# A change to a kernel

A Trainium2 kernel in raw Bass. Each change is traced through the code before it is run; then its result is given, and at the end why.

## The inputs

From the reference program:

~~~python
kernel_name = 'mk_hybrid_d1_jaxref_r8_55ced4'
~~~

The reference program's inputs, by name, type and shape:

~~~text
L0_attn_a_x: float32 [8, 256, 256]
L0_attn_a_nu_log: float32 [32]
L0_attn_a_theta_log: float32 [32]
L0_attn_a_B_re: float32 [32, 256]
L0_attn_a_B_im: float32 [32, 256]
L0_attn_a_C_re: float32 [256, 32]
L0_attn_a_C_im: float32 [256, 32]
L0_attn_a_D: float32 [256]
L0_attn_b_Wq: float32 [256, 256]
L0_attn_b_bq: float32 [256]
L0_attn_b_Wk: float32 [256, 256]
L0_attn_b_bk: float32 [256]
L0_attn_b_Wv: float32 [256, 256]
L0_attn_b_bv: float32 [256]
L0_attn_b_Wo: float32 [256, 256]
L0_attn_b_bo: float32 [256]
L0_ffn_W_up: float32 [1024, 256]
L0_ffn_W_gate: float32 [1024, 256]
L0_ffn_W_down: float32 [256, 1024]
~~~

## The kernel

This version passes the check below. Parts that the changes do not touch are left out, as marked.

~~~python
import concourse.bass as bass
from concourse import mybir
from contextlib import ExitStack
def hybrid_block_kernel(nc, x, nu, theta, b_maps, c_maps, dvec,
                        wq, bq, wk, bk, wv, bv, wo, bo, w_up, w_gate, w_down, out):
    F32, F16, BF16, I32 = mybir.dt.float32, mybir.dt.float16, mybir.dt.bfloat16, mybir.dt.int32
    ALU, ACT, AX = mybir.AluOpType, mybir.ActivationFunctionType, mybir.AxisListType
    P = 128
    B, T, D = x.shape
    TT = T // P
    KD = D // P
    FE = w_up.shape[1]
    NE = FE // P
    H = 16
# ... lines 15 to 17 left out
    HG = 4
    NG = H // HG
# ... lines 20 to 29 left out
    Q_PART = (0, 1, 2, 0, 0, 1)
    K_PART = (0, 1, 0, 1, 2, 0)
    NORM_SCALE = (1.0, UP, 1.0, UP)
    ctx = ExitStack()
    with ctx:
        def sb(name, shape, dt):
            return ctx.enter_context(nc.sbuf_tensor(name, shape, dt))
        def sem(name):
            return ctx.enter_context(nc.semaphore(name))
        wu_q = sb("wu_q", [P, KD, FE], F16)
        wg_q = sb("wg_q", [P, KD, FE], F16)
        wd_q = sb("wd_q", [P, NE, D], F16)
# ... lines 42 to 44 left out
        wo_s = sb("wo_s", [P, KD, D], F32)
# ... lines 46 to 70 left out
        k_down = sb("k_down", [P, 2], F32)
# ... lines 72 to 77 left out
        xin = sb("xin", [P, TT, D], F32)
        x1 = sb("x1", [P, TT, D], F32)
        x2 = sb("x2", [P, TT, D], F32)
        x2b = sb("x2b", [P, TT, D], F32)
        x3 = sb("x3", [P, TT, D], F32)
        x4 = sb("x4", [P, TT, D], F32)
        xd = sb("xd", [P, TT, D], F32)
        h = [sb(f"h{n}", [P, TT, D], F32) for n in range(4)]
        stats = sb("stats", [P, 4, TT, 6], F32)
        mv = sb("mv", [P, 4, TT, 2], F32)
        vs = sb("vs", [P, 4, TT], F32)
        rstd = sb("rstd", [P, 4, TT], F32)
        hT = {n: sb(f"h{n}T", [P, KD, T], F32) for n in (0, 2)}
        hT_hi = {n: sb(f"h{n}T_hi", [P, KD, T], F16) for n in (1, 3)}
        hT_lo = {n: sb(f"h{n}T_lo", [P, KD, T], F16) for n in (1, 3)}
        rec = sb("rec", [P, 4, T], F32)
# ... lines 94 to 96 left out
        hid = sb("hid", [P, 2, 2, T], F32)
        hid_hi = sb("hid_hi", [P, NE, T], F16)
        hid_lo = sb("hid_lo", [P, NE, T], F16)
# ... lines 100 to 104 left out
        v_s = sb("v_s", [P, TT, H, 2 * HD], F32)
        nmax = sb("nmax", [P, TT, H], F32)
        nmax_r = sb("nmax_r", [P, TT, H], F32)
        nmax_p = sb("nmax_p", [P, TT, 3, H], BF16)
# ... lines 109 to 111 left out
        rsum = sb("rsum", [P, TT, H], F32)
        o = sb("o", [P, TT, D], F32)
        oT = sb("oT", [P, KD, T], F32)
        absw = [absw0[:, :], pexp[:, :, :].rearrange("p a s -> p (a s)")[:, 0:KD * FE],
                q_even[:, :, :].rearrange("p h t -> p (h t)").bitcast(F32)]
        signs = [sign0[:, :], uT[:, :, :].rearrange("p a t -> p (a t)").bitcast(F16),
                 parts[:, :, :, :].rearrange("p a m t -> p (a m t)")[:, 0:KD * FE].bitcast(F16)]
        q_st, k_st = ([even, w_f[m][:, :].bitcast(BF16).rearrange("p (h t) -> p h t", h=H)]
                      for m, even in enumerate((q_even, k_even)))
        ffn_ps = [ctx.enter_context(nc.psum_tensor(f"ffn_ps{n}", [P, 2, T], F32)) for n in range(3)]
        att_ps = ctx.enter_context(nc.psum_tensor("att_ps", [P, 3, 512], F32))
# ... lines 123 to 128 stand in the diff
        s_wf = [sem(f"ffn_weight{m}_in") for m in range(3)]
        s_const = sem("constants_ready")
        s_abs = sem("weight_abs_sums")
        s_tot = sem("weight_totals")
        s_sgn = [sem(f"ffn_weight{m}_signs") for m in range(3)]
        s_quant = [sem(f"ffn_weight{m}_quantised") for m in range(3)]
# ... lines 135 to 150 left out
        s_st0 = [sem(f"stats{n}_ready") for n in range(4)]
        s_mv = [sem(f"moments{n}_ready") for n in range(4)]
# ... lines 153 to 156 left out
        s_hi = [sem(f"norm{n}T_copied") for n in range(4)]
# ... lines 158 to 165 left out
        s_ug = [sem(f"up_gate{f}_done") for f in range(2)]
        s_th = [sem(f"tanh{f}_done") for f in range(2)]
        s_up1 = [sem(f"gated_up{f}_ready") for f in range(2)]
        s_hid = [sem(f"hidden{f}_ready") for f in range(2)]
        s_hhi = [sem(f"hidden{f}_high_ready") for f in range(2)]
        s_hlo = [sem(f"hidden{f}_low_ready") for f in range(2)]
        s_dn = [sem(f"down{f}_done") for f in range(2)]
# ... lines 173 to 191 left out
        s_ut = sem("heads_turned")
        s_rs = sem("row_sums_inverted")
        s_on = sem("heads_normalised")
        s_ot = sem("attention_turned_back")
        s_oT = sem("attention_ready")
        s_xbo = sem("bias_added")
# ... lines 198 to 203 stand in the diff
            (bu_w[:, :, :, :], b_maps.rearrange("(k p) m n -> p k m n", p=P)),
            (c_w[:, :], c_maps),
            (d_b[:, :], dvec.partition_broadcast(P)),
        ]
        att_weights = [
            (bq_c[:, :], bq), (bk_c[:, :], bk),
# ... lines 210 to 213 left out
            (wo_s[:, :, :], wo.rearrange("(k p) o -> p k o", p=P)),
        ]
        def settled(eng):
            eng.nop(nofuse=True)
        block = ctx.enter_context(nc.Block())
        @block.sync
        def _(sp):
            x_v = x.rearrange("b (t p) d -> b p t d", p=P)
            o_v = out.rearrange("b (t p) d -> b p t d", p=P)
            sp.dma_start(nu_c[:, :], nu).then_inc(s_nu, 16)
            sp.dma_start(th_c[:, :], theta).then_inc(s_nu, 16)
            sp.dma_start(xin[:, :, :], x_v[0]).then_inc(s_x, 16)
            for dst, src in maps:
                sp.dma_start(dst, src).then_inc(s_maps, 16)
            for m, w in enumerate((w_up, w_gate, w_down)):
                sp.dma_start(w_f[m][:, :].rearrange("p (k e) -> p k e", e=w.shape[1]),
                             w.rearrange("(k p) e -> p k e", p=P)).then_inc(s_wf[m], 16)
            for dst, src in att_weights:
                sp.dma_start(dst, src).then_inc(s_w, 16)
            def load_x(q):
                sp.wait_ge(s_xd, q * TT)
                sp.wait_ge(s_h[0], q)
                sp.dma_start(xin[:, :, :], x_v[q]).then_inc(s_x, 16)
            def stack(odd, m, a):
                part = (Q_PART, K_PART)[m]
                for c in range(len(part)):
                    if part[c] == a:
                        rows = (q_st, k_st)[m][odd][c * HD:(c + 1) * HD].rearrange("i (g k) t -> i g (k t)", g=HT)
                        src = parts[:, a, m * KD:(m + 1) * KD, :].rearrange("p k t -> p (k t)")
                        sp.dma_start(rows, src).then_inc(s_st, 16)
            def first_stacks():
                sp.wait_ge(s_down_q, 2)
                for m in range(2):
                    for a in range(3):
                        sp.wait_ge(s_first, m * 4 + (1, 3, 4)[a])
                        stack(0, m, a)
            def stacks(q, odd):
                for a, ready in enumerate((s_p0, s_p1, s_p2)):
                    sp.wait_ge(ready, q)
                    for m in range(2):
                        stack(odd, m, a)
            def max_rows(q, odd):
                sp.wait_ge(s_ms, q + 1)
                for a in range(3):
                    sp.dma_start(q_st[odd][CR + a:CR + a + 1], nmax_t[a * H:(a + 1) * H]).then_inc(s_mr, 16)
            def store(q):
                sp.wait_ge(s_res[1], q + 1)
                sp.dma_start(o_v[q], x4[:, :, :]).then_inc(s_out, 16)
            def first_trip():
                load_x(2)
                sp.wait_ge(s_ones, 1)
                sp.wait_ge(s_quant[1], NE // 2)
                sp.dma_start(k_st[1][CR:CR + 3], k_even[CR:CR + 3]).then_inc(s_odd, 16)
# ... lines 267 to 271 left out
            def trip(b, odd, load=True):
                if load:
                    load_x(b + 3)
                max_rows(b, odd)
                sp.wait_ge(s_lt, b * N2)
                settled(sp)
                stacks(b + 1, 1 - odd)
                store(b - 1)
                sp.wait_ge(s_out, b * 16)
                settled(sp)
            def last_trip(b, odd):
                max_rows(b, odd)
                store(b - 1)
                sp.wait_ge(s_out, b * 16)
            load_x(1)
            first_trip()
            second_trip()
            with nc.sync.Fori(1, B - 4, 2) as b:
                trip(b, 1)
                trip(b + 1, 0)
# ... lines 292 to 299 stand in the diff
            n = [0]
            def link(ins):
                n[0] += 1
                ins.then_inc(s_pprep, 1)
                pool.wait_ge(s_pprep, n[0])
            g.iota(steps_i[:, :], pattern=[[1, T]], base=0, channel_multiplier=0)
# ... lines 306 to 311 left out
            def norm_rstd(n_, q):
                pool.wait_ge(s_mv[n_], q + 1)
                settled(pool)
                g.tensor_scalar(vs[:, n_], mv[:, n_, :, 1], LN_EPS, NORM_SCALE[n_] ** -2,
                                ALU.add, ALU.mult).then_inc(s_vs[n_], 1)
                pool.wait_ge(s_vs[n_], q + 1)
                g.tensor_tensor(rstd[:, n_], vs[:, n_], expo[:, 0:1].to_broadcast([P, TT]),
                                ALU.pow).then_inc(s_rstd[n_], 1)
            def skip(q, apart=False):
                pool.wait_ge(s_h[0], q + 1)
                for t in range(TT):
                    g.tensor_tensor(xd[:, t], h[0][:, t], d_b[:, :], ALU.mult).then_inc(s_dh, 1)
                if apart:
                    pool.wait_ge(s_rec, q * 2 + 2)
                for t in range(TT):
                    pool.wait_ge(s_dh, q * TT + t + 1)
                    g.tensor_tensor(xd[:, t], xd[:, t], xin[:, t], ALU.add).then_inc(s_xd, 1)
            def hidden_low(f, q, u):
                pool.wait_ge(s_hhi[f], q * (NE // 2) + u + 1)
                g.tensor_tensor(hid_lo[:, 2 * u:2 * u + 2], hid[:, u % 2], hid_hi[:, 2 * u:2 * u + 2],
                                ALU.subtract).then_inc(s_hlo[f], 1)
            def quantise_down(u):
# ... lines 334 to 336 left out
                mag, sgn_w = (t.rearrange("p (k e) -> p k e", e=D)[:, at] for t in (absw[2], signs[2]))
                g.tensor_scalar(mag, mag, whalf[:, 2:3], None, ALU.is_gt).then_inc(s_over, 1)
                pool.wait_ge(s_over, u - 1)
                g.tensor_tensor(wd_q[:, at], mag, sgn_w, ALU.mult).then_inc(s_down_q, 1)
            def add_bias(q, first):
# ... lines 342 to 344 left out
                for t in range(TT):
                    ins = g.tensor_tensor(x2b[:, t], x2[:, t], bo_b[:, :], ALU.add)
                ins.then_inc(s_xbo, 1)
            def mask(q, k):
                v = pexp[:, k % 2]
                for m, blocks in enumerate((v[:, 0:HG * T].rearrange("p (h q) -> p h q", h=HG)[:, :, 0:P],
                                            v[:, HG * T:SLOT].rearrange("p (h q) -> p h q", h=HG))):
                    pool.wait_ge(s_exp, q * N2 + 2 * k + m + 1)
                    settled(pool)
# ... lines 354 to 381 left out
            def second_trip():
                add_bias(0, first=True)
                for u in range(1, NE // 2):
# ... lines 385 to 395 left out
            def trip(b, rec=True, load=True):
# ... lines 397 to 402 left out
                if rec:
# ... lines 404 to 416 left out
                if rec:
# ... lines 418 to 429 left out
            first_trip()
            second_trip()
            with nc.gpsimd.Fori(1, B - 3) as b:
                trip(b)
            trip(B - 3, load=False)
# ... lines 435 to 449 stand in the diff
                    act.wait_ge(s_up1[f], q * (NE // 2) + u - 1)
                a.activation(th[:, u % 2], ffn_ps[2 * u % 3][:, :], ACT.Tanh,
                             scale=k_tanh[:, 0:1]).then_inc(s_th[f], 1)
            def high(f, q, u):
                act.wait_ge(s_hid[f], q * (NE // 2) + u + 1)
                a.copy(hid_hi[:, 2 * u:2 * u + 2], hid[:, u % 2]).then_inc(s_hhi[f], 1)
            def swiglu(f, q, us):
                for u in us:
                    tanh(f, q, u)
                    if u:
                        high(f, q, u - 1)
            def biased(q, m):
                act.wait_ge(s_qk, q * 2 + m + 1)
                for t in range(KD):
                    ins = a.activation(qk[:, m * KD + t], att_ps[:, m, t * T:(t + 1) * T], ACT.Identity,
                                       bias=(bq4, bk_c)[m][:, t:t + 1], scale=(HD ** -0.5, 1.0)[m])
                ins.then_inc(s_qkb, 1)
            def max_turned(q):
                act.wait_ge(s_mt, q + 1)
                a.copy(nmax_t[:, :], att_side[0:3 * H, 0:P].bitcast(BF16)).then_inc(s_ms, 1)
            def exp(q, k):
                if k >= 2:
                    act.wait_ge(s_pv, q * NG + k - 1)
                for m, (c0, c1, src) in enumerate((
                        (0, HG * T, att_ps[:, 0:2, :].rearrange("p a b -> p (a b)")),
                        (HG * T, SLOT, att_ps[:, 2, :]))):
                    act.wait_ge(s_lt, q * N2 + 2 * k + m + 1)
                    a.activation(pexp[:, k % 2, c0:c1], src, ACT.Exp).then_inc(s_exp, 1)
            def copy_heads(q, half):
                act.wait_ge(s_pv, q * NG + 2 * half + 2)
                a.copy(uT[:, half], att_side[:, :]).then_inc(s_uc, 1)
            def copy_oT(q):
                act.wait_ge(s_ot, q + 1)
                a.copy(oT[:, :, :], att_ps[:, 2, :].rearrange("p (k t) -> p k t", k=KD)).then_inc(s_oT, 1)
# ... lines 484 to 490 left out
            copy_hT(0, 0)
# ... lines 492 to 507 left out
            copy_hT(1, 0)
# ... lines 509 to 512 left out
            def first_trip():
# ... lines 514 to 529 left out
                copy_hT(1, 1)
                biased(0, 1)
                tanh(0, 1, 0)
                tanh(0, 1, 1)
                high(0, 1, 0)
            def second_trip():
                copy_hT(0, 2)
                swiglu(0, 1, (2, 3))
                high(0, 1, 3)
                copy_hT(2, 1)
                max_turned(0)
                biased(1, 0)
                copy_hT(1, 2)
                biased(1, 1)
                exp(0, 0)
                exp(0, 1)
                tanh(0, 2, 0)
                exp(0, 2)
                copy_heads(0, 0)
                exp(0, 3)
                tanh(0, 2, 1)
                copy_heads(0, 1)
                high(0, 2, 0)
                copy_oT(0)
            def trip(b, rec=True):
                if rec:
                    copy_hT(0, b + 2)
                tanh(0, b + 1, 2)
                high(0, b + 1, 1)
                tanh(0, b + 1, 3)
                copy_hT(3, b - 1)
                high(0, b + 1, 2)
                high(0, b + 1, 3)
                act.wait_ge(s_dn[0], b + 2)
                tanh(1, b - 1, 0)
                copy_hT(2, b + 1)
                tanh(1, b - 1, 1)
                max_turned(b)
                biased(b + 1, 0)
                high(1, b - 1, 0)
                biased(b + 1, 1)
                if rec:
                    copy_hT(1, b + 2)
                exp(b, 0)
                tanh(1, b - 1, 2)
                high(1, b - 1, 1)
                exp(b, 1)
                tanh(1, b - 1, 3)
                exp(b, 2)
                high(1, b - 1, 2)
                copy_heads(b, 0)
                exp(b, 3)
                high(1, b - 1, 3)
                if rec:
                    tanh(0, b + 2, 0)
                copy_heads(b, 1)
                copy_oT(b)
                if rec:
                    tanh(0, b + 2, 1)
                    act.wait_ge(s_dn[1], b)
                    high(0, b + 2, 0)
# ... lines 591 to 610 stand in the diff
            with nc.scalar.Fori(1, B - 2) as b:
# ... lines 612 to 618 stand in the diff
        def _(dve):
            v = nc.vector
            n = [0]
            def link(ins):
                n[0] += 1
                ins.then_inc(s_prep, 1)
                dve.wait_ge(s_prep, n[0])
            def moments(m, q, src):
                for t in range(TT):
                    ins = v.bn_stats(stats[:, m, t], src[:, t])
                ins.then_inc(s_st0[m], 1)
                dve.wait_ge(s_st0[m], q + 1)
                settled(dve)
                for t in range(TT):
                    ins = v.bn_aggr(mv[:, m, t], stats[:, m, t])
                ins.then_inc(s_mv[m], 1)
            def normalise(m, q, src):
                dve.wait_ge(s_rstd[m], q + 1)
                for t in range(TT):
# ... lines 638 to 646 stand in the diff
                v.scalar_tensor_tensor(rec[:, 0], att_side[:, 0:T], col[:, 5:6], cos_t[:, :], ALU.mult, ALU.mult)
                v.scalar_tensor_tensor(rec[:, 1], att_side[:, T:2 * T], col[:, 12:13], sin_t[:, :], ALU.mult,
                                       ALU.mult).then_inc(s_rot, 1)
                dve.wait_ge(s_rot, q * 2 + 1)
                v.tensor_tensor(rec[:, 2], rec[:, 0], rec[:, 1], ALU.add).then_inc(s_rot, 1)
                dve.wait_ge(s_rot, q * 2 + 2)
                v.tensor_tensor_scan(rec[:, 3], decay[:, :], rec[:, 2], 0.0, ALU.mult, ALU.add).then_inc(s_rec, 1)
                dve.wait_ge(s_rec, q * 2 + 1)
                v.tensor_tensor(rec_o[:, :], rec[:, 3], rot_out[:, :], ALU.mult).then_inc(s_rec, 1)
            def residual1(q):
                dve.wait_ge(s_xd, q * TT + TT)
                dve.wait_ge(s_y, q + 1)
                v.tensor_tensor(x1[:, :, :].rearrange("p t d -> p (t d)"), att_side[:, :],
                                xd[:, :, :].rearrange("p t d -> p (t d)"), ALU.add).then_inc(s_x1, 1)
                dve.wait_ge(s_x1, q + 1)
            def hidden(f, q, ks):
                for k in ks:
                    u = k // 2
                    if k % 2 == 0:
                        dve.wait_ge(s_th[f], q * (NE // 2) + u + 1)
                        if u >= 2:
                            dve.wait_ge(s_hlo[f], q * (NE // 2) + u - 1)
                        v.scalar_tensor_tensor(up1[:, u % 2], th[:, u % 2], 1.0, ffn_ps[k % 3][:, :],
                                               ALU.add, ALU.mult).then_inc(s_up1[f], 1)
                    else:
                        dve.wait_ge(s_ug[f], q * NE + k + 1)
                        dve.wait_ge(s_up1[f], q * (NE // 2) + u + 1)
                        v.scalar_tensor_tensor(hid[:, u % 2], up1[:, u % 2], KHID, ffn_ps[k % 3][:, :],
                                               ALU.mult, ALU.mult).then_inc(s_hid[f], 1)
            def ffn_residual(f, q, src, dst):
                dve.wait_ge(s_dn[f], q + 1)
                v.scalar_tensor_tensor(dst[:, :, :].rearrange("p t d -> p (t d)"), ffn_side[:, :], k_down[:, 1:2],
                                       src[:, :, :].rearrange("p t d -> p (t d)"),
                                       ALU.mult, ALU.add).then_inc(s_res[f], 1)
            def take_v(q):
                dve.wait_ge(s_v, q + 1)
                for t in range(TT):
                    ins = v.tensor_tensor(v_s[:, t, :, 0:HD],
                                          att_ps[:, 2, t * D:(t + 1) * D].rearrange("p (h d) -> p h d", h=H),
                                          bv_b[:, :].rearrange("p (h d) -> p h d", h=H), ALU.add)
                ins.then_inc(s_vr, 1)
            def first_parts(m):
# ... lines 689 to 692 left out
                v.tensor_tensor(qk_r[:, ts, :], qk[:, ts, :], parts[:, 0, ts], ALU.subtract).then_inc(s_first, 1)
# ... lines 694 to 696 left out
                v.tensor_tensor(parts[:, 2, ts], qk_r[:, ts, :], parts[:, 1, ts], ALU.subtract).then_inc(s_first, 1)
# ... lines 698 to 703 left out
            def rest1(q):
                dve.wait_ge(s_p0, q)
                v.tensor_tensor(qk_r[:, :, :], qk[:, :, :], parts[:, 0], ALU.subtract).then_inc(s_r1, 1)
            def part2(q):
                dve.wait_ge(s_p1, q)
                v.tensor_tensor(parts[:, 2], qk_r[:, :, :], parts[:, 1], ALU.subtract).then_inc(s_p2, 1)
            def row_max(q, g):
                hs = slice(g * HG, (g + 1) * HG)
                dve.wait_ge(s_s, q * N2 + 2 * g + 1)
                v.tensor_reduce(nmax[:, 1, hs], att_ps[:, 0:2, :].rearrange("p a (h k) -> p (a h) k", k=T), AX.X,
                                ALU.max, negate=True).then_inc(s_max, 1)
                dve.wait_ge(s_s, q * N2 + 2 * g + 2)
                v.tensor_reduce(nmax[:, 0, hs], att_ps[:, 2, :].rearrange("p (h k) -> p h k", k=P), AX.X,
                                ALU.max, negate=True).then_inc(s_max, 1)
            def max_parts(q):
# ... lines 719 to 721 left out
                v.tensor_tensor(nmax_r[:, :, :], nmax[:, :, :], nmax_p[:, :, 0], ALU.subtract).then_inc(s_mp, 1)
# ... lines 723 to 725 left out
                v.tensor_tensor(nmax_p[:, :, 2], nmax_r[:, :, :], nmax_p[:, :, 1], ALU.subtract).then_inc(s_mp, 1)
# ... lines 727 to 736 left out
            def residual3(q, dst):
                dve.wait_ge(s_wo, q + 1)
                dve.wait_ge(s_xbo, q + 1)
                v.tensor_tensor(dst[:, :, :].rearrange("p t d -> p (t d)"), att_side[:, :],
                                x2b[:, :, :].rearrange("p t d -> p (t d)"), ALU.add).then_inc(s_x3, 1)
                dve.wait_ge(s_x3, q + 1)
# ... lines 743 to 748 left out
            v.tensor_scalar(col[:, 2:3], col[:, 0:1], -1.0, -1.0, ALU.mult, ALU.add).then_inc(s_mag, 1)
# ... lines 750 to 754 left out
            v.tensor_scalar(col[:, 4:5], col[:, 11:12], 1.0, 0.0, ALU.add, ALU.max).then_inc(s_omg, 1)
# ... lines 756 to 766 left out
            v.tensor_tensor(turn[:, 0], turn[:, 1], turn[:, 2], ALU.subtract).then_inc(s_phase, 1)
# ... lines 768 to 770 left out
            v.tensor_tensor(turn[:, 1], turn[:, 1], turn[:, 2], ALU.subtract).then_inc(s_phase, 1)
# ... lines 772 to 782 left out
            def quantise(m, us):
                for u in us:
# ... lines 785 to 792 left out
                    v.scalar_tensor_tensor(out, mag, whalf[:, m:m + 1], sgn_w, ALU.is_gt,
                                           ALU.mult).then_inc(s_quant[m], 1)
            recurrence(0)
            threshold(0)
            v.tensor_scalar(k_tanh[:, :], wscale[:, 0:1], 0.5 / UP, None, ALU.mult).then_inc(s_tab, 1)
# ... lines 798 to 809 left out
            v.tensor_scalar(whalf[:, 2:3], wscale[:, 2:3], 0.5, None, ALU.mult).then_inc(s_half, 1)
# ... lines 811 to 840 left out
            def second_trip():
# ... lines 842 to 846 left out
                dve.wait_ge(s_xbo, 1)
# ... lines 848 to 863 left out
                hidden(0, 2, (0,))
                normalise(0, 3, xin)
                hidden(0, 2, (1, 2))
                dve.wait_ge(s_pv, NG)
# ... lines 868 to 870 left out
                hidden(0, 2, (3,))
                residual3(0, x3)
            def trip(b, rec=True, load=True):
                moments(3, b - 1, x3)
                row_max(b, 0)
                normalise(3, b - 1, x3)
                hidden(0, b + 1, (4,))
                row_max(b, 1)
                hidden(0, b + 1, (5,))
                low(3, b - 1)
                hidden(0, b + 1, (6, 7))
                row_max(b, 2)
                if rec:
                    recurrence(b + 2)
                dve.wait_ge(s_xbo, b + 1)
                ffn_residual(0, b + 1, x1, x2)
                dve.wait_ge(s_res[0], b + 2)
                moments(2, b + 1, x2)
                normalise(2, b + 1, x2)
                row_max(b, 3)
                max_parts(b)
                if rec:
                    residual1(b + 2)
                hidden(1, b - 1, (0,))
                if rec:
                    moments(1, b + 2, x1)
                hidden(1, b - 1, (1,))
                if rec:
                    normalise(1, b + 2, x1)
                hidden(1, b - 1, (2, 3))
                part0(b + 1)
                if rec:
                    low(1, b + 2)
                hidden(1, b - 1, (4,))
                rest1(b + 1)
                hidden(1, b - 1, (5,))
                part1(b + 1)
                if load:
                    dve.wait_ge(s_x, b * 16 + 64)
                    moments(0, b + 3, xin)
                hidden(1, b - 1, (6,))
                part2(b + 1)
                hidden(1, b - 1, (7,))
                if rec:
                    dve.wait_ge(s_hlo[1], b * (NE // 2) - 1)
                    hidden(0, b + 2, (0,))
                dve.wait_ge(s_pv, b * NG + NG)
                take_v(b + 1)
                normalise_heads(b, 0)
                normalise_heads(b, 1)
                if load:
                    normalise(0, b + 3, xin)
                if rec:
                    hidden(0, b + 2, (1,))
                    dve.wait_ge(s_hlo[1], b * (NE // 2))
# ... lines 926 to 949 stand in the diff
            second_trip()
            with nc.vector.Fori(1, B - 3) as b:
                trip(b)
# ... lines 953 to 970 stand in the diff
                pe.wait_ge(s_hi[0], q + 1)
                for m in range(2):
                    for c in range(KD):
                        ins = t_.matmul(att_side[:, m * T:(m + 1) * T], bu_w[:, c, m], hT[0][:, c],
                                        start=(c == 0), stop=(c == KD - 1))
                ins.then_inc(s_bu, 1)
            def output_map(q):
                pe.wait_ge(s_rec, q * 2 + 2)
                for t in range(TT):
                    ins = t_.matmul(att_side[:, t * D:(t + 1) * D], rec_o[:, t * P:(t + 1) * P], c_w[:, :],
                                    start=True, stop=True)
                ins.then_inc(s_y, 1)
            def up_gate(f, q, ks, fresh=False):
                m = 2 * f + 1
                if ks[0] == 0:
                    pe.wait_ge(s_hi[m], q + 1)
                    pe.wait_ge(s_lo[m], q + 1)
                for k in ks:
                    u, j = k // 2, k % 2
                    if fresh:
                        pe.wait_ge(s_quant[j], u + 1)
                    if k >= 3 and j:
                        pe.wait_ge(s_up1[f], q * (NE // 2) + u)
                    elif k >= 3:
                        pe.wait_ge(s_hid[f], q * (NE // 2) + u - 1)
                    for e in (2 * u, 2 * u + 1):
                        for c in range(KD):
                            for part, src in enumerate((hT_hi[m], hT_lo[m])):
                                ins = t_.matmul(ffn_ps[k % 3][:, e % 2], (wu_q, wg_q)[j][:, c, e * P:(e + 1) * P],
                                                src[:, c], start=(c == 0 and part == 0),
                                                stop=(c == KD - 1 and part == 1))
                    ins.then_inc(s_ug[f], 1)
            def down(f, q, t, fresh=False):
                for e in range(NE):
                    if fresh and e < NE // 2:
                        pe.wait_ge(s_quant[2], e // 2 + 1)
                    elif fresh:
                        pe.wait_ge(s_down_q, e // 2 - 1)
                    if t == 0 and e in (0, NE - 2):
                        pe.wait_ge(s_hlo[f], q * (NE // 2) + NE // 2 - (e == 0))
                    for part, src in enumerate((hid_hi, hid_lo)):
                        ins = t_.matmul(ffn_side[:, t * D:(t + 1) * D], src[:, e, t * P:(t + 1) * P], wd_q[:, e],
                                        start=(e == 0 and part == 0), stop=(e == NE - 1 and part == 1))
                if t == TT - 1:
                    ins.then_inc(s_dn[f], 1)
            def project(q, m):
                pe.wait_ge(s_hi[2], q + 1)
                for t in range(KD):
                    for c in range(KD):
                        ins = t_.matmul(att_ps[:, m, t * T:(t + 1) * T], (wq_s, wk_s)[m][:, c, t * P:(t + 1) * P],
                                        hT[2][:, c], start=(c == 0), stop=(c == KD - 1))
                ins.then_inc(s_qk, 1)
            def project_v(q):
                for t in range(TT):
                    for c in range(KD):
                        ins = t_.matmul(att_ps[:, 2, t * D:(t + 1) * D], hT[2][:, c, t * P:(t + 1) * P],
                                        wv_s[:, c], start=(c == 0), stop=(c == KD - 1))
                ins.then_inc(s_v, 1)
            def scores(q, g, odd):
                if g == 0:
                    pe.wait_ge(s_st, q * ST + ST)
                    pe.wait_ge(s_vr, q + 1)
                else:
                    pe.wait_ge(s_max, q * N2 + 2 * g - 1)
                m2 = causal[:, :].unsqueeze(1).to_broadcast([P, 2, P])
                for j in range(HG // 2):
                    t_.matmul(att_ps[:, j, :].rearrange("p (h k) -> p h k", h=2)[:, :, P:T], ident_b[:, :], m2,
                              start=True, stop=False, skip_group_check=True)
                    for hh in range(2):
                        hd = g * HG + 2 * j + hh
                        ins = t_.matmul(att_ps[:, j, hh * T:(hh + 1) * T], q_st[odd][0:CR, hd, P:T], k_st[odd][0:CR, hd],
                                        start=False, stop=(hh == 1), skip_group_check=True)
                ins.then_inc(s_s, 1)
                if g:
                    pe.wait_ge(s_max, q * N2 + 2 * g)
                m4 = causal[:, :].unsqueeze(1).to_broadcast([P, HG, P])
                t_.matmul(att_ps[:, 2, :].rearrange("p (h k) -> p h k", h=HG), ident_b[:, :], m4,
                          start=True, stop=False, skip_group_check=True)
                for hh in range(HG):
                    hd = g * HG + hh
                    ins = t_.matmul(att_ps[:, 2, hh * P:(hh + 1) * P], q_st[odd][0:CR, hd, 0:P],
                                    k_st[odd][0:CR, hd, 0:P],
                                    start=False, stop=(hh == HG - 1), skip_group_check=True)
                ins.then_inc(s_s, 1)
# ... lines 1055 to 1061 left out
            def logits_t(q, g, odd):
                if g == 0:
                    pe.wait_ge(s_mr, q * 48 + 48)
                    pe.wait_ge(s_max, q * N2 + N2)
                else:
                    pe.wait_ge(s_exp, q * N2 + 2 * g - 1)
                for hh in range(HG):
                    hd = g * HG + hh
                    ins = t_.matmul(att_ps[:, hh // 2, (hh % 2) * T:(hh % 2 + 1) * T], k_st[odd][0:CR + 3, hd, 0:P],
                                    q_st[odd][0:CR + 3, hd], start=True, stop=True)
                ins.then_inc(s_lt, 1)
                if g:
                    pe.wait_ge(s_exp, q * N2 + 2 * g)
                for hh in range(HG):
                    hd = g * HG + hh
                    ins = t_.matmul(att_ps[:, 2, hh * P:(hh + 1) * P], k_st[odd][0:CR + 3, hd, P:T],
                                    q_st[odd][0:CR + 3, hd, P:T], start=True, stop=True)
                ins.then_inc(s_lt, 1)
            def weigh_v(q, g):
                pe.wait_ge(s_msk, q * N2 + 2 * g + 1)
                if g == 2:
                    pe.wait_ge(s_uc, q * 2 + 1)
                c0 = (g % 2) * T
                for hh in range(HG):
                    t_.matmul(att_side[32 * hh:32 * hh + 32, c0:c0 + T], v_s[:, 0, g * HG + hh],
                              pexp[:, g % 2, hh * T:(hh + 1) * T], start=True, stop=False, skip_group_check=True)
                pe.wait_ge(s_msk, q * N2 + 2 * g + 2)
                for hh in range(HG):
                    ins = t_.matmul(att_side[32 * hh:32 * hh + 32, c0 + P:c0 + T], v_s[:, 1, g * HG + hh],
                                    pexp[:, g % 2, HG * T + hh * P:HG * T + (hh + 1) * P],
                                    start=False, stop=True, skip_group_check=True)
                ins.then_inc(s_pv, 1)
# ... lines 1094 to 1109 left out
            def project_out(q):
                pe.wait_ge(s_oT, q + 1)
                for t in range(TT):
                    for c in range(KD):
                        ins = t_.matmul(att_side[:, t * D:(t + 1) * D], oT[:, c, t * P:(t + 1) * P], wo_s[:, c],
                                        start=(c == 0), stop=(c == KD - 1))
                ins.then_inc(s_wo, 1)
# ... lines 1117 to 1121 left out
            def total(m):
                pe.wait_ge(s_abs, m + 1)
                t_.matmul(att_ps[:, m, 0:1], ones[:, :], wsum[:, m:m + 1], start=True, stop=True).then_inc(s_tot, 1)
# ... lines 1125 to 1146 left out
            def second_trip():
# ... lines 1148 to 1180 left out
                up_gate(0, 2, (3,))
                pe.wait_ge(s_vr, 2)
                turn_back(0)
                project_out(0)
            def trip(b, odd, rec=True):
                pe.wait_ge(s_x3, b)
                if rec:
                    transpose_norm(0, b + 2)
                scores(b, 0, odd)
                up_gate(0, b + 1, (4, 5))
                scores(b, 1, odd)
                up_gate(0, b + 1, (6,))
                transpose_norm(3, b - 1)
                up_gate(0, b + 1, (7,))
                if rec:
                    input_maps(b + 2)
                scores(b, 2, odd)
                pe.wait_ge(s_hi[3], b)
                pe.wait_ge(s_lo[3], b)
                down(0, b + 1, 0)
                down(0, b + 1, 1)
                up_gate(1, b - 1, (0,))
                scores(b, 3, odd)
                up_gate(1, b - 1, (1, 2))
                transpose_norm(2, b + 1)
                if rec:
# ... lines 1207 to 1209 left out
                if rec:
# ... lines 1211 to 1213 left out
                up_gate(1, b - 1, (3, 4))
                if rec:
                    pe.wait_ge(s_hi[2], b + 2)
                    transpose_norm(1, b + 2)
                pe.wait_ge(s_qkb, b * 2 + 4)
                logits_t(b, 0, odd)
                up_gate(1, b - 1, (5,))
                logits_t(b, 1, odd)
                up_gate(1, b - 1, (6,))
                weigh_v(b, 0)
                logits_t(b, 2, odd)
                up_gate(1, b - 1, (7,))
                weigh_v(b, 1)
                logits_t(b, 3, odd)
                if rec:
                    pe.wait_ge(s_up1[1], b * (NE // 2))
                    up_gate(0, b + 2, (0,))
                weigh_v(b, 2)
                weigh_v(b, 3)
# ... lines 1233 to 1236 left out
                if rec:
                    pe.wait_ge(s_hid[1], b * (NE // 2))
                    up_gate(0, b + 2, (1,))
                down(1, b - 1, 0)
                pe.wait_ge(s_vr, b + 2)
                turn_back(b)
# ... lines 1243 to 1272 stand in the diff
            pe.wait_ge(s_ones, 1)
            second_trip()
            pe.wait_ge(s_odd, 16)
            with nc.tensor.Fori(1, B - 4, 2) as b:
                trip(b, 1)
                trip(b + 1, 0)
# ... lines 1279 to 1289 stand in the diff
    from concourse.bass_utils import run_bass_kernel_spmd
    a = {k.replace("L0_attn_a_", "a_").replace("L0_attn_b_", "b_").replace("L0_ffn_", "f_"): np.asarray(v)
         for k, v in inputs.items()}
    heads = lambda w: w.reshape(8, 2, 16, 256).transpose(3, 1, 2, 0).reshape(256, 256)
    bias = lambda b: b.reshape(8, 2, 16).transpose(2, 0, 1).reshape(128, 2)
    b_re, b_im, c_re, c_im = (a[k].T for k in ("a_B_re", "a_B_im", "a_C_re", "a_C_im"))
# ... lines 1296 to 1315 left out
~~~

## The check

Each version is built for the chip and then run in the instruction-level simulator with its race detector on. The run must end, and the outputs must be finite and agree with the reference within bounds. A version can fail by a data race, a semaphore race, a deadlock, NaN or inf, wrong values, a read of memory that it has not written, or a refusal by the build. The simulator fills memory that was never written with NaN and refuses most reads of bytes that still belong to an earlier tile. The race detector takes semaphore waits and drains, with what follows from them, as order. Queue order serves between TensorE's matmuls and transposes, except in the row-tile case below; on another engine it does not order a compute instruction's write after an earlier compute instruction's read, whatever the distance. It also counts as data races, when nothing orders them, two engines on one PSUM bank and 32-partition quadrant, reads included; two matmuls from different row tiles of one tiling mode into one bank and quadrant; and two Pool instructions in which different Q7 cores both read or both write the same 16 partitions, the cores being counted from each operand's start partition. A wait on an engine's compute instruction covers its earlier compute instructions. Most reads of SBUF or PSUM bytes last written under another tensor's name are refused, padding included.

## Change 1, to the kernel above

~~~diff
--- before.py
+++ after.py
@@ -123,6 +123,8 @@
         att_side = ctx.enter_context(nc.psum_tensor("att_side", [P, 512], F32))
         ffn_side = ctx.enter_context(nc.psum_tensor("ffn_side", [P, 512], F32))
         side = [att_side, ffn_side, ffn_side, ffn_side]
+        last_wo = (att_side[:, 0:D], att_ps[:, 1, 0:D])
+        last_down = (ffn_side[:, 0:D], att_ps[:, 0, 0:D])
         s_nu = sem("nu_theta_in")
         s_maps = sem("recurrence_maps_in")
         s_w = sem("attention_weights_in")
@@ -198,6 +200,10 @@
         s_wo = sem("wo_done")
         s_x3 = sem("x3_ready")
         s_out = sem("out_written")
+        s_wo_half = sem("last_wo_halves_done")
+        s_last = sem("last_norm_steps")
+        s_dn_half = sem("last_down_halves_done")
+        s_res_half = sem("last_residual_halves_ready")
         N2 = 2 * NG
         ST = 16 * (len(Q_PART) + len(K_PART))
         maps = [
@@ -292,8 +298,10 @@
             trip(B - 3, 1, load=False)
             trip(B - 2, 0, load=False)
             last_trip(B - 1, 1)
-            store(B - 1)
-            sp.wait_ge(s_out, B * 16)
+            for t in range(TT):
+                sp.wait_ge(s_res_half, t + 1)
+                sp.dma_start(o_v[B - 1][:, t], x4[:, t]).then_inc(s_out, 16)
+            sp.wait_ge(s_out, (B + 1) * 16)
         @block.gpsimd
         def _(pool):
             g = nc.gpsimd
@@ -435,15 +443,16 @@
             trip(B - 2, load=False, rec=False)
             last_trip(B - 1)
             norm_rstd(3, B - 1)
-            for u in range(NE // 2):
+            for u in range(NE // 2 - 1):
                 hidden_low(1, B - 1, u)
         @block.scalar
         def _(act):
             a = nc.scalar
-            def copy_hT(n, q):
+            def copy_hT(n, q, src=None):
                 act.wait_ge(s_tr[n], q + 1)
                 dst = hT[n] if n in hT else hT_hi[n]
-                a.copy(dst[:, :, :], side[n][:, :].rearrange("p (k t) -> p k t", k=KD)).then_inc(s_hi[n], 1)
+                src = side[n] if src is None else src
+                a.copy(dst[:, :, :], src[:, :].rearrange("p (k t) -> p k t", k=KD)).then_inc(s_hi[n], 1)
             def tanh(f, q, u):
                 act.wait_ge(s_ug[f], q * NE + 2 * u + 1)
                 if u >= 2:
@@ -591,20 +600,20 @@
             def last_trip(b):
                 copy_hT(3, b - 1)
                 tanh(1, b - 1, 0)
+                max_turned(b)
                 tanh(1, b - 1, 1)
-                max_turned(b)
                 high(1, b - 1, 0)
+                exp(b, 0)
+                tanh(1, b - 1, 2)
+                exp(b, 1)
                 high(1, b - 1, 1)
-                tanh(1, b - 1, 2)
-                tanh(1, b - 1, 3)
-                exp(b, 0)
-                high(1, b - 1, 2)
-                exp(b, 1)
                 exp(b, 2)
                 copy_heads(b, 0)
+                tanh(1, b - 1, 3)
                 exp(b, 3)
+                high(1, b - 1, 2)
+                copy_heads(b, 1)
                 high(1, b - 1, 3)
-                copy_heads(b, 1)
                 copy_oT(b)
             first_trip()
             second_trip()
@@ -612,7 +621,7 @@
                 trip(b)
             trip(B - 2, rec=False)
             last_trip(B - 1)
-            copy_hT(3, B - 1)
+            copy_hT(3, B - 1, att_side)
             swiglu(1, B - 1, range(NE // 2))
             high(1, B - 1, NE // 2 - 1)
         @block.vector
@@ -638,9 +647,10 @@
                     ins = v.tensor_scalar(h[m][:, t], src[:, t], mv[:, m, t, 0:1], rstd[:, m, t:t + 1],
                                           ALU.subtract, ALU.mult)
                 ins.then_inc(s_h[m], 1)
-            def low(m, q):
+            def low(m, q, src=None):
                 dve.wait_ge(s_hi[m], q + 1)
-                v.tensor_tensor(hT_lo[m][:, :, :], side[m][:, :].rearrange("p (k t) -> p k t", k=KD),
+                src = side[m] if src is None else src
+                v.tensor_tensor(hT_lo[m][:, :, :], src[:, :].rearrange("p (k t) -> p k t", k=KD),
                                 hT_hi[m][:, :, :], ALU.subtract).then_inc(s_lo[m], 1)
             def recurrence(q):
                 dve.wait_ge(s_bu, q + 1)
@@ -926,24 +936,33 @@
                     hidden(0, b + 2, (2,))
                 ffn_residual(1, b - 1, x3, x4)
                 dve.wait_ge(s_res[1], b)
+                if not rec:
+                    row_max(b + 1, 0)
                 residual3(b, x3)
                 if rec:
                     hidden(0, b + 2, (3,))
             def last_trip(b):
                 moments(3, b - 1, x3)
-                row_max(b, 0)
+                row_max(b, 1)
                 normalise(3, b - 1, x3)
-                row_max(b, 1)
+                row_max(b, 2)
                 low(3, b - 1)
-                row_max(b, 2)
-                hidden(1, b - 1, (0,))
                 row_max(b, 3)
                 max_parts(b)
-                hidden(1, b - 1, range(1, NE))
+                hidden(1, b - 1, range(NE))
                 normalise_heads(b, 0)
                 normalise_heads(b, 1)
-                residual3(b, x1)
-                moments(3, b, x1)
+                dve.wait_ge(s_xbo, b + 1)
+                for t in range(TT):
+                    dve.wait_ge(s_wo_half, t + 1)
+                    v.tensor_tensor(x1[:, t], last_wo[t], x2b[:, t], ALU.add).then_inc(s_last, 1)
+                    dve.wait_ge(s_last, 2 * t + 1)
+                    v.bn_stats(stats[:, 3, t], x1[:, t]).then_inc(s_last, 1)
+                dve.wait_ge(s_last, 2 * TT)
+                settled(dve)
+                for t in range(TT):
+                    ins = v.bn_aggr(mv[:, 3, t], stats[:, 3, t])
+                ins.then_inc(s_mv[3], 1)
                 normalise(3, b, x1)
                 ffn_residual(1, b - 1, x3, x4)
             first_trip()
@@ -953,18 +972,24 @@
             trip(B - 3, load=False)
             trip(B - 2, load=False, rec=False)
             last_trip(B - 1)
-            low(3, B - 1)
+            low(3, B - 1, att_side)
             hidden(1, B - 1, range(NE))
+            dve.wait_ge(s_hhi[1], B * (NE // 2))
+            v.tensor_tensor(hid_lo[:, NE - 2:NE], hid[:, 1], hid_hi[:, NE - 2:NE], ALU.subtract).then_inc(s_hlo[1], 1)
             dve.wait_ge(s_out, (B - 1) * 16)
-            ffn_residual(1, B - 1, x1, x4)
+            for t, src in enumerate(last_down):
+                dve.wait_ge(s_dn_half, t + 1)
+                v.scalar_tensor_tensor(x4[:, t], src, k_down[:, 1:2], x1[:, t], ALU.mult,
+                                       ALU.add).then_inc(s_res_half, 1)
         @block.tensor
         def _(pe):
             t_ = nc.tensor
-            def transpose_norm(m, q):
+            def transpose_norm(m, q, out=None):
                 pe.wait_ge(s_h[m], q + 1)
+                out = side[m] if out is None else out
                 for t in range(TT):
                     for c in range(KD):
-                        ins = t_.transpose(side[m][:, c * T + t * P:c * T + (t + 1) * P],
+                        ins = t_.transpose(out[:, c * T + t * P:c * T + (t + 1) * P],
                                            h[m][:, t, c * P:(c + 1) * P], ident[:, :])
                 ins.then_inc(s_tr[m], 1)
             def input_maps(q):
@@ -1243,30 +1268,41 @@
                 if rec:
                     up_gate(0, b + 2, (2,))
                 down(1, b - 1, 1)
+                if not rec:
+                    pe.wait_ge(s_oT, b + 1)
+                    scores(b + 1, 0, 1 - odd)
                 project_out(b)
                 if rec:
                     up_gate(0, b + 2, (3,))
             def last_trip(b, odd):
+                scores(b, 1, odd)
+                scores(b, 2, odd)
+                transpose_norm(3, b - 1)
+                scores(b, 3, odd)
+                up_gate(1, b - 1, (0, 1, 2))
                 pe.wait_ge(s_x3, b)
-                scores(b, 0, odd)
-                scores(b, 1, odd)
-                transpose_norm(3, b - 1)
-                scores(b, 2, odd)
-                up_gate(1, b - 1, (0, 1))
-                scores(b, 3, odd)
-                up_gate(1, b - 1, (2, 3))
                 turn_max(b)
-                up_gate(1, b - 1, (4, 5, 6, 7))
+                up_gate(1, b - 1, (3, 4))
                 logits_t(b, 0, odd)
                 logits_t(b, 1, odd)
-                for g in range(NG):
-                    weigh_v(b, g)
-                    if g + 2 < NG:
-                        logits_t(b, g + 2, odd)
+                up_gate(1, b - 1, (5,))
+                weigh_v(b, 0)
+                logits_t(b, 2, odd)
+                weigh_v(b, 1)
+                up_gate(1, b - 1, (6,))
+                logits_t(b, 3, odd)
+                weigh_v(b, 2)
+                up_gate(1, b - 1, (7,))
+                weigh_v(b, 3)
                 turn_heads(b, 0)
                 turn_heads(b, 1)
                 turn_back(b)
-                project_out(b)
+                pe.wait_ge(s_oT, b + 1)
+                for t in range(TT):
+                    for c in range(KD):
+                        ins = t_.matmul(last_wo[t], oT[:, c, t * P:(t + 1) * P], wo_s[:, c],
+                                        start=(c == 0), stop=(c == KD - 1))
+                    ins.then_inc(s_wo_half, 1)
                 down(1, b - 1, 0)
                 down(1, b - 1, 1)
             first_trip()
@@ -1279,11 +1315,19 @@
             trip(B - 3, 1)
             trip(B - 2, 0, rec=False)
             last_trip(B - 1, 1)
+            pe.wait_ge(s_last, 2 * TT)
+            transpose_norm(3, B - 1, att_side)
+            up_gate(1, B - 1, range(NE))
             pe.wait_ge(s_res[1], B - 1)
-            transpose_norm(3, B - 1)
-            up_gate(1, B - 1, range(NE))
-            down(1, B - 1, 0)
-            down(1, B - 1, 1)
+            for e0, e1 in ((0, NE - 2), (NE - 2, NE)):
+                pe.wait_ge(s_hlo[1], (B - 1) * (NE // 2) + e1 // 2)
+                for t, dst in enumerate(last_down):
+                    for e in range(e0, e1):
+                        for part, src in enumerate((hid_hi, hid_lo)):
+                            ins = t_.matmul(dst, src[:, e, t * P:(t + 1) * P], wd_q[:, e],
+                                            start=(e == 0 and part == 0), stop=(e == NE - 1 and part == 1))
+                    if e1 == NE:
+                        ins.then_inc(s_dn_half, 1)
 def kernel(**inputs):
     import numpy as np
     import concourse.bacc as bacc
~~~

### Trace

Step 1. The diff, hunk by hunk.
- PSUM views: `last_wo` = att_side and att_ps bank 1; `last_down` = ffn_side and att_ps bank 0.
- Four new semaphores.
- SP: the final store becomes TT = 2 half DMAs; the total is (B+1)*16.
- Pool: the tail loop of `hidden_low(1, B - 1, u)` loses its last u.
- ACT: `copy_hT` gets `src`; `last_trip` is reordered; the tail copies from att_side.
- DVE: `low` gets `src`; `row_max(b + 1, 0)` moves into the `not rec` trip; the last residual and moments are split; a new subtract writes hid_lo[:, NE-2:NE] and increments `s_hlo[1]`; the last residual is split.
- PE: `transpose_norm` gets `out`; `scores(b + 1, 0, ...)` moves earlier; `last_trip` is reordered; last projection and last down product are split by half and by e range.

Step 2. Store counts. Stores 0 to B-2 give (B-1)*16, and two halves add 32, so `sp.wait_ge(s_out, (B + 1) * 16)` is exact. DVE waits `(B - 1) * 16` before writing x4. Can a half DMA fill that count? No: SP issues it only after `s_res_half`, which follows that wait. `x4[:, t]` is read only after its own increment.

Step 3. Early scores. In trip(B-2), PE waits `s_oT` B-1, then runs scores(B-1, 0, 1). These need `s_st` from SP's stacks(b+1), issued before store(b-1), and `s_vr` ≥ B from `take_v(b + 1)`, which DVE issues before `normalise_heads`. att_ps bank 2 was last read by copy_oT, which `s_oT` covers; banks 0 and 1 were last read by DVE's `normalise_heads`, which `turn_back`, and so copy_oT, waits for. Does DVE's `row_max(b + 1, 0)` before `residual3(b, x3)` block anything? PE issues the scores before `project_out(b)`, and ffn_residual's down product is earlier still. No cycle.

Step 4. last_trip of PE against ACT and DVE. With NE = 8 (s_down_q and u ranges fit 4 pairs), f = 1, q = B-2:
- up_gate 0,1,2 need no ring wait; 3 waits `s_up1` +1 (hidden 0, tanh 0); 4 waits `s_hid` +1.
- `turn_max` follows scores 3, and DVE's `max_parts` precedes `hidden`, so it does not depend on tanh.
- ACT: tanh 0, max_turned, tanh 1, high 0, exp 0, tanh 2 (needs up_gate 4), exp 1, high 1, exp 2.
- exp 2 needs weigh_v(0), which needs up_gate 5 issued; that waits `s_up1` +2, met by tanh 1.
- up_gate 6 waits `s_hid` +2 (hidden 3); up_gate 7 waits `s_up1` +3 (tanh 2).
- tanh 3 needs up_gate 6, issued before logits 3.

The printed engines progress. The Pool order of masks against `hidden_low` in its last_trip is left out. If hidden_low 2 stood ahead of mask 1 there, high 2 after exp 3 would block; the printed lines do not settle it.

Step 5. Wait `pe.wait_ge(s_x3, b)` moves past the scores and the transposition. It guards att_side; the scores write att_ps and `transpose_norm(3, b - 1)` writes ffn_side, whose last reader ffn_residual precedes normalise on DVE, thus `s_h[3]`. turn_max comes after the wait.

Step 6. Split projection. PE waits `s_oT` B, writes att_side, then bank 1. DVE reads att_side after `s_wo_half` 1 while PE writes another bank, which the Trainium skill's PSUM page allows. `s_last` runs 1,2,3,4, all from DVE in order, and the waits are 1, 3, 4. PE's `pe.wait_ge(s_last, 2 * TT)` orders both PSUM reads before the transposition into att_side. `s_mv[3]` reaches B, as Pool's norm_rstd(3, B-1) needs. ACT reads att_side after `s_tr[3]` and DVE after `s_hi[3]`, so these two readers are ordered.

Step 7. Split down product. ffn_side is freed by `pe.wait_ge(s_res[1], B - 1)`. t = 0 and t = 1 accumulate in separate banks, so the second `start=True` clears no bits of the first. The second e range resumes with start False. Values are right provided the operands are ready.

Step 8. Readiness of hid_lo. PE waits `s_hlo[1]` ≥ (B-1)*4 + 3 before e = 0 to 5, and ≥ B*4 before e = 6, 7. Let base = (B-1)*4. Pool now increments for u = 0, 1, 2; DVE increments for u = 3. Is the DVE increment ordered after Pool's u = 2?

DVE's lines before it: hidden at k = 4 waits `s_hlo` base+1, at k = 6 waits base+2. So Pool u = 0 and 1 are complete. No wait for base+3 exists on DVE. Then `dve.wait_ge(s_hhi[1], B * (NE // 2))` asks for ACT's high 3. ACT's high(u) waits only `s_hid`, and tanh waits `s_ug` and `s_up1`; none waits on `s_hlo`. PE's up_gate 7 waits `s_up1` only. So nothing carries Pool's u = 2 completion to DVE.

Step 9. Consequence. Pool u = 2 starts at `s_hhi` base+3; DVE u = 3 starts at base+4. With the count at base+2, either increment may bring it to base+3. If DVE's lands first, PE passes `s_hlo` ≥ base+3 and reads hid_lo[:, 4:6] while Pool may still be writing it. In the old code all four came from Pool, a single in-order engine, so base+3 meant u = 2. Timing would usually let Pool finish first, but a chain of waits does not enforce that. The GPSIMD page also gives a two-input elementwise operation about twice the Vector time, so the margin is not wide.

Step 10. The rest of that DVE instruction: hid[:, 1] is its own output, read after ACT's copy of it; hid_hi[6:8] is covered by the `s_hhi` wait; hid_lo[6:8] was last read by down(1, B-2), which precedes `ffn_residual(1, b - 1, ...)` on DVE. Operands are SBUF and legal. No further fault.

Step 11. Weighing. The one fault the printed lines establish is a threshold on `s_hlo[1]` that increments of two unordered engines can meet. That is a semaphore race, and the data race on hid_lo[:, 4:6] follows from it. Numbers would most likely be right in the simulated timing. A hang by the unseen Pool order is possible but not shown. The forecast is a semaphore race.

Verdict before the run: it fails with a semaphore race (chance of passing: 12 in 100).

### Result

The version failed with a semaphore race.

~~~text
SemaphoreRace: DVE (I-2152) increments semaphore 179:hidden1_low_ready from 31 to 32 and is not ordered after PE (I-4808)'s wait for it >= 31, which can be met by Pool (I-732) (incremented it to 31) and also by this update: on hardware the wait may pass after either.
~~~

## Trying a fix

Steps 8 and 9 found this fault. DVE I-2152 makes the new u = 3 increment of `s_hlo[1]`, 31 to 32; Pool I-732 makes u = 2's, to 31; PE I-4808 waits for 31. DVE needs its own wait for 31 before its subtract.

~~~diff
--- before.py
+++ after.py
@@ -976,4 +976,5 @@
             hidden(1, B - 1, range(NE))
             dve.wait_ge(s_hhi[1], B * (NE // 2))
+            dve.wait_ge(s_hlo[1], B * (NE // 2) - 1)
             v.tensor_tensor(hid_lo[:, NE - 2:NE], hid[:, 1], hid_hi[:, NE - 2:NE], ALU.subtract).then_inc(s_hlo[1], 1)
             dve.wait_ge(s_out, (B - 1) * 16)
~~~

The new DVE wait for 31 can be met only by Pool's u = 2 increment, because DVE's own comes later in its order. The DVE increment thus follows everything that PE's wait counted. Pool's u = 2 needs only `s_hhi[1]` at 31 from ACT, so no cycle appears. No count changes. The remaining risk is a second fault hidden by the first, such as a missing order in the reordered last trip. Chance of passing: 86 in 100.

The patched version passed the check.

The run confirms that the added wait removes the race and that the reordered last trip completes with agreeing values; the patched version was not run on a chip. The patch cures the fault and changes no PE threshold. It gives up the possible overlap of DVE's last subtract with Pool's subtract for u = 2. The new wait would serve equally well just before DVE's `s_hhi[1]` wait.

## Why change 1 failed

The rule, shown by the message, is that an increment which a wait did not count, but which could stand in for one that it counted, must be ordered after that wait, or after the increments that it counted. Before the change all four increments came from Pool in order, and that order protected the intermediate threshold.

A chip could be harmed: if DVE's increment landed first, PE could read `hid_lo[:, 4:6]` before Pool had written it. The Trainium skill's architecture page says that the engines synchronise only through semaphores. No wrong value was shown.

The trace in hindsight. Steps 8 and 9 decided it. The doubt in step 4, which rested on the left-out Pool order of masks and `hidden_low`, is settled for the simulator: the patched version leaves that order unchanged and ends. The data race inferred in step 9 is not named by the message.

To carry over. When the last of a series of increments moves to another engine, check each intermediate threshold on that semaphore: unless the moved increment is ordered after the increments which that threshold counts, or after the waiter's wait, it can stand in for an increment that the waiter relied on.
